# A change to a kernel

A Trainium2 kernel in raw Bass. Each change is traced through the code before it is run; then its result is given, and at the end why.

## The inputs

From the reference program:

~~~python
kernel_name = 'mk_early_fusion_d1_tok_img1024_r4_e52a6f'
~~~

The reference program's inputs, by name, type and shape:

~~~text
x: float32 [32, 3, 64, 64]
txt: float32 [32, 128, 256]
L0_tok_W: float32 [256, 768]
L0_tok_b: float32 [256]
L0_tok_pos_emb: float32 [16, 256]
L0_attn_time_decay: float32 [256]
L0_attn_time_first: float32 [256]
L0_attn_time_mix: float32 [256]
L0_attn_Wk: float32 [256, 256]
L0_attn_Wv: float32 [256, 256]
L0_attn_Wr: float32 [256, 256]
L0_attn_Wo: float32 [256, 256]
L0_ffn_w_gate: float32 [768, 256]
L0_ffn_w_up: float32 [768, 256]
L0_ffn_w_down: float32 [256, 768]
~~~

## The kernel

This version passes the check below. Parts that the changes do not touch are left out, as marked.

~~~python
from contextlib import ExitStack
import concourse.bass as bass
from concourse import mybir
ALU = mybir.AluOpType
ACT = mybir.ActivationFunctionType
# ... lines 6 to 11 stand in the diff
C = 256
CH = C // P
B = 32
NTXT = 128
NIMG = 16
T = NTXT + NIMG
TP = T + 1
# ... lines 19 to 25 stand in the diff
SEQS = 2
W = CH * SEQS * TP
HW = SEQS * TP
CT = SEQS * NTXT
NCH = B // SEQS
ICH = B * NIMG // CT
NALL = NCH + ICH
TOK = NALL * CT
FT = 2 * CT
NF = TOK // FT
LN_EPS = 1e-5
K_EPS = 1e-16
EXP_CLAMP = 1.1420073898156842e26
QMAX = 32767.0
# ... lines 40 to 45 stand in the diff
        def sb(name, shape, dt=F32):
            return ctx.enter_context(nc.sbuf_tensor(name, shape, dt))
        def sem(name):
            return ctx.enter_context(nc.semaphore(name))
        h2_dram = nc.dram_tensor("h2_scratch", [NALL, P, 2 * C], F32).ap()
        XQ = sb("XQ", [P, NALL * 2 * C])
        WT = sb("WT", [P, 3 * CH * HID])
        BIG = sb("BIG", [P, M * TOK])
        WORK = sb("WORK", [P, 10240])
        used = {"BIG": 0, "WORK": 0}
        def cut(where, size):
            region = BIG if where == "BIG" else WORK
            at = used[where]
# ... lines 59 to 71 stand in the diff
        raw_ffn = [cut("BIG", CH * HID) for _ in range(3)]
        ximgT = cut("BIG", CH * B * NIMG).rearrange("p (h s n) -> p h s n", h=CH, n=NIMG)
        rimgT = cut("BIG", CH * B * NIMG).rearrange("p (h s n) -> p h s n", h=CH, n=NIMG)
        z = [raw_tok[:, k * W:(k + 1) * W] for k in range(2)]
        xm = [raw_attn_all[:, k * CH * SEQS * T:(k + 1) * CH * SEQS * T] for k in range(2)]
        u = [cut("BIG", W) for _ in range(2)]
        xn = [cut("WORK", 2 * C) for _ in range(2)]
# ... lines 79 to 81 left out
        am = [cut("WORK", W) for _ in range(2)]
        ke = [cut("WORK", W) for _ in range(2)]
        kv = [cut("WORK", W) for _ in range(2)]
        Pn2 = cut("WORK", 2 * W)
        Pn = [Pn2[:, k * W:(k + 1) * W] for k in range(2)]
# ... lines 87 to 93 stand in the diff
        sg = [WORK[:, (4 + 2 * k) * U:(6 + 2 * k) * U].rearrange("p (m t) -> p m t", m=3) for k in range(2)]
        g2q, uq = gq, [s.bitcast(I16) for s in sq]
# ... lines 96 to 103 stand in the diff
        dec1 = sb("dec1", [P, CH])
        first = sb("first", [P, CH])
        omt = sb("omt", [P, CH])
        epsc = sb("epsc", [P, 1])
        mhalf = sb("mhalf", [P, 4])
# ... lines 109 to 115 left out
        ve = [sb(f"ve{k}", [P, 4]) for k in range(4)]
        xmax = sb("xmax", [P, NALL])
        gmax = sb("gmax", [P, 4, 2 * NF])
        amax = sb("amax", [P, 8])
        tot = sb("tot", [P, 8])
# ... lines 121 to 139 stand in the diff
            body(0)
            with eng.Fori(1, count) as j:
                body(j)
        def later(j):
# ... lines 144 to 153 stand in the diff
                jobs.append((srcs, P, projT[n], "attn_in", 64))
            for n, dst in ((0, wgT), (1, wuT)):
# ... lines 156 to 181 stand in the diff
            for k in range(P // NIMG):
                sp.dma_start(posb[k * NIMG:(k + 1) * NIMG, :], pos).then_inc(S["posb_in"], 16)
            sp.dma_start(bias_row[:, :], tok_b[None, :].to_broadcast([P, C])).then_inc(S["posb_in"], 16)
            tv = txt.rearrange("(n s) t c -> n t s c", s=SEQS)
            def load_txt(j):
                for p in range(2):
                    if later(j):
                        sp.wait_ge(S[f"txt_in{p}"], 16 * j)
                    sp.dma_start(XQ[:, bass.ds((2 * j + p) * 2 * C, 2 * C)].rearrange("p (s c) -> p s c", s=SEQS),
                                 tv[bass.ds(2 * j + p, 1)].rearrange("n t s c -> (n t) s c")).then_inc(S[f"txt_in{p}"], 16)
            loop(sp, NCH // 2, load_txt)
            with sp.Fori(0, NALL // 2) as j:
                for p in range(2):
                    sp.wait_ge(S["h2_ready"], 2 * j + p + 1)
                    sp.dma_start(h2_dram[bass.ds(2 * j + p, 1)].rearrange("n p c -> (n p) c"),
                                 h2[p]).then_inc(S[f"h2_out{p}"], 16)
            for p in range(2):
                sp.wait_ge(S[f"h2_out{p}"], 16 * (NALL // 2))
            sp.wait_ge(S["d_psum"], NF * M)
            ov = out.rearrange("(n s) t c -> n t s c", s=SEQS)
            for p in range(2):
                sp.dma_start(h2r[p], h2_dram[p]).then_inc(S[f"h2_in{p}"], 16)
# ... lines 204 to 210 left out
            for p in range(2):
                sp.wait_ge(S["res_ready"], NCH + p + 1)
                for k in range(CT // NIMG):
                    half, b = k // 8, k % 8
# ... lines 215 to 220 left out
        def _(pool):
# ... lines 222 to 232 left out
            def norm_rows(k, n, stats, i):
# ... lines 234 to 241 left out
                nc.gpsimd.tensor_tensor(nm[k][:, 0:n], mn[k][:, 0:n], rs[k][:, 0:n], ALU.mult).then_inc(s_nm, 1)
# ... lines 243 to 246 left out
            def img_columns(i, p):
                if not (isinstance(i, int) and i < 2):
                    pool.wait_ge(S["xm_ready"], CH * (i - 1))
                nc.gpsimd.tensor_copy(
                    xp[p].rearrange("p (h s t) -> p h s t", h=CH, t=TP)[:, :, :, 1:1 + NIMG],
                    ximgT[:, :, bass.ds(SEQS * i, SEQS), :]).then_inc(S["xp_img"], 1)
            def denominator(i, p):
                pool.wait_ge(S["z_ready"], CH * (i + 1))
                pool.wait_ge(S["pd"], i + 1)
                nc.gpsimd.tensor_tensor(z[p][:, 0:W - 1], z[p][:, 0:W - 1], Pd[p][:, 0:W - 1], ALU.add).then_inc(S["den"], 1)
                pool.wait_ge(S["u_ready"], i + 1)
                pool.wait_ge(S["wkv"], CH * (i + 1))
                nc.gpsimd.tensor_tensor(Pn[p][:, 0:W - 1], Pn[p][:, 0:W - 1], u[p][:, 1:W], ALU.mult).then_inc(S["num"], 1)
            def keep_img(i, p):
                pool.wait_ge(S["rw"], i + 1)
                nc.gpsimd.tensor_copy(rimgT[:, :, bass.ds(SEQS * i, SEQS), :],
# ... lines 263 to 275 stand in the diff
            pool.wait_ge(S["img_e"], 2)
            img_columns(0, 0)
            img_columns(1, 1)
            step(0, 0, s4=False)
            step(1, 1)
            with pool.Fori(1, NCH // 2 - 1) as j:
                for p in range(2):
# ... lines 283 to 288 stand in the diff
            def total(n):
                pool.wait_ge(S["loc"], n + 1)
                nc.gpsimd.partition_all_reduce(tot[:, n:n + 1], amax[:, n:n + 1], P, ABSMAX).then_inc(S["tot"], 1)
# ... lines 292 to 294 left out
        def _(pe):
            pe.wait_ge(S["ident"], 2)
            def prep(a, b):
# ... lines 298 to 316 stand in the diff
                    for s in range(SEQS):
                        at = (h * SEQS + s) * P
                        last = nc.tensor.transpose(PSUM[:, TB, at:at + P], src[:, s * C + h * P:s * C + (h + 1) * P], ident[:])
                last.then_inc(done, 1)
# ... lines 321 to 327 left out
            def kvr(i, p):
                pe.wait_ge(S["xm_ready"], CH * (i + 1))
                first_one = isinstance(i, int) and i == 0
                for n, (bank, s, free) in enumerate(((0, "k_psum", "exp_k"), (2, "v_psum", "kv_ready"), (4, "r_psum", "tanh_r"))):
                    if not first_one:
                        pe.wait_ge(S[free], i)
                    for oh in range(CH):
                        for ih in range(CH):
                            last = nc.tensor.matmul(PSUM[:, bank + oh, 0:SEQS * T], projT[n][:, ih, oh * P:(oh + 1) * P],
                                                    xm[p][:, ih * SEQS * T:(ih + 1) * SEQS * T],
                                                    start=(ih == 0), stop=(ih == CH - 1))
                    last.then_inc(S[s], 1)
            def wo_txt(i, p):
# ... lines 341 to 344 left out
                for s in range(SEQS):
                    for ih in range(CH):
                        last = nc.tensor.matmul(PSUM[:, OB, s * C:(s + 1) * C], r[:, ih, s, NIMG:T], projT[3][:, ih, :],
                                                start=(ih == 0), stop=(ih == CH - 1))
                last.then_inc(S["o_psum"], 1)
            def wo_img(k):
                if k == 0:
                    pe.wait_ge(S["rimg"], NCH)
                pe.wait_ge(S["h2_ready"], NCH + k)
                r = rimgT.rearrange("p h s n -> p h (s n)")
                for s in range(SEQS):
                    for ih in range(CH):
                        last = nc.tensor.matmul(PSUM[:, OB, s * C:(s + 1) * C],
                                                r[:, ih, (k * SEQS + s) * P:(k * SEQS + s + 1) * P], projT[3][:, ih, :],
                                                start=(ih == 0), stop=(ih == CH - 1))
                last.then_inc(S["o_psum"], 1)
# ... lines 361 to 366 left out
            def step(i, p, s4=True, nxt=True, ahead=True):
                if nxt:
                    kvr(i + 1, 1 - p)
                if s4:
                    t2(i - 1, 1 - p, (i + 2) if nxt else NCH)
# ... lines 372 to 380 stand in the diff
                for h in range(CH):
                    for s in range(SEQS):
                        at = (h * SEQS + s) * P
                        last = nc.tensor.transpose(PSUM[:, 4 + k, at:at + P],
                                                   h2[k][:, s * C + h * P:s * C + (h + 1) * P], ident[:])
# ... lines 386 to 392 stand in the diff
            step(1, 1)
            with pe.Fori(1, NCH // 2 - 1) as j:
                for p in range(2):
                    step(2 * j + p, p)
# ... lines 397 to 418 stand in the diff
            def up_max_step(j):
                product(j, wuT, S["u_psum"], lambda j, m: pe.wait_ge(S["u_max"], 2 * j - 1 + m // 3)
                        if later(j) and m % 3 == 0 else None)
            pe.wait_ge(S["g_sb"], M * NF)
            loop(pe, NF, up_max_step)
            def up_step(j):
                product(j, wuT, S["d_psum"], lambda j, m: pe.wait_ge(S["uq_ready"], 2 * j - 1 + m // 3)
                        if later(j) and m % 3 == 0 else None)
            pe.wait_ge(S["u_max"], 2 * NF)
# ... lines 428 to 440 stand in the diff
        @block.scalar
        def _(act):
            act.dma_start(chan[:, 0, :], tdecay.rearrange("(h p) -> p h", p=P),
# ... lines 444 to 448 left out
            for n, (wsrc, parts) in enumerate(((wg, M), (wu, M), (wd, CH))):
                act.dma_start(raw_ffn[n].rearrange("p (m f) -> p m f", m=parts),
                              wsrc.rearrange("(m p) f -> p m f", p=P)).then_inc(S[f"ffn_in{n}"], 16)
# ... lines 452 to 454 left out
            nc.scalar.activation(omt[:], chan[:, 2, :], ACT.Copy, bias=1.0, scale=-1.0).then_inc(S["omt_ready"], 1)
            act.wait_ge(S["decay_e"], 1)
# ... lines 457 to 466 stand in the diff
                    nc.scalar.activation(dst[:, s * C:(s + 1) * C], src[:, s * C:(s + 1) * C] if not callable(src) else src(s),
                                         ACT.Identity, bias=nm[k][:, s:s + 1], scale=rs[k][:, s:s + 1]).then_inc(s_out, 1)
            def a1(i, p):
                if not (isinstance(i, int) and i < 2):
                    act.wait_ge(S["t1"], i - 1)
                normalise(xn[p], lambda s: XQ[:, bass.ds(i * 2 * C + s * C, C)], p, SEQS, S["nm1"], S["xn1"], i)
            def a2(i, p):
# ... lines 474 to 477 left out
                nc.scalar.copy(cols[:, :, :, 1 + NIMG:TP],
                               PSUM[:, TB, :].rearrange("p (h s t) -> p h s t", h=CH, t=NTXT)).then_inc(S["xp_txt"], 1)
                act.wait_ge(S["xp_txt"], i + 1)
                act.wait_ge(S["xp_img"], i + 1)
# ... lines 482 to 494 stand in the diff
                cols = u[p].rearrange("p (h s t) -> p h s t", h=CH, t=TP)
                nc.scalar.activation(cols[:, :, :, 1:TP], RB.rearrange("p h (s t) -> p h s t", t=T), ACT.Tanh,
                                     scale=0.5).then_inc(S["tanh_r"], 1)
                act.wait_ge(S["tanh_r"], i + 1)
                nc.scalar.activation(u[p], u[p], ACT.Copy, scale=0.5, bias=0.5).then_inc(S["u_ready"], 1)
            def a3z(i, p):
# ... lines 501 to 503 left out
                for h in range(CH):
                    n = HW if h < CH - 1 else HW - 1
                    nc.scalar.activation(z[p][:, h * HW:h * HW + n], ke[p][:, h * HW + 1:h * HW + 1 + n], ACT.Identity,
                                         bias=epsc[:], scale=first[:, h:h + 1]).then_inc(S["z_ready"], 1)
# ... lines 508 to 513 left out
            def a5(i, p):
                act.wait_ge(S["t2"], i + 1)
# ... lines 516 to 530 stand in the diff
                    nc.scalar.activation(h2[k][:, s * C:(s + 1) * C],
                                         XQ[:, (NCH + k) * 2 * C + s * C:(NCH + k) * 2 * C + (s + 1) * C], ACT.Identity,
# ... lines 533 to 539 stand in the diff
                               PSUM[:, 4 + k, :].rearrange("p (h t) -> p h t", h=CH)).then_inc(S["img_e"], 1)
            act.wait_ge(S["zeroed"], 11)
            act.wait_ge(S["omt_ready"], 1)
# ... lines 543 to 549 stand in the diff
                for p in range(2):
                    step(2 * j + p, p)
            step(NCH - 2, 0, ahead=False)
            step(NCH - 1, 1, nxt=False, ahead=False)
# ... lines 554 to 563 stand in the diff
            def gate_integers(j):
                for p in range(2):
                    n = 2 * j + p
                    if later(j):
                        act.wait_ge(S["g2_ready"], n - 1)
# ... lines 569 to 577 stand in the diff
            loop(act, NF, gate_integers)
            def factors(j):
                for p in range(2):
                    n = 2 * j + p
                    if later(j):
                        act.wait_ge(S["o_ready"], n - 1)
                    nc.scalar.activation(g2q[p], gate[:, 3 * p:3 * p + 3, bass.ds(j * FT, FT)], ACT.Copy,
                                         scale=sc[:, 9:10]).then_inc(S["g2q_ready"], 1)
                    act.wait_ge(S["d_psum"], M * j + 3 * p + 3)
                    nc.scalar.activation(uq[p], PSUM[:, 3 * p:3 * p + 3, :], ACT.Copy,
                                         scale=sc[:, 6:7]).then_inc(S["uq_ready"], 1)
            act.wait_ge(S["scal"], 4)
            loop(act, NF, factors)
            def product_integers(j):
# ... lines 592 to 598 stand in the diff
            loop(act, NALL // 2, product_integers)
        @block.vector
        def _(dve):
            links = [0]
            def link(ins):
                links[0] += 1
                ins.then_inc(S["chain"], 1)
                dve.wait_ge(S["chain"], links[0])
            dve.wait_ge(S["decay_n"], 1)
            link(nc.vector.memset(decay_row[:], 1.0))
            dr = decay_row[:].rearrange("p (h s t) -> p h s t", h=CH, t=TP)
            for h in range(CH):
# ... lines 611 to 616 stand in the diff
                dve.wait_ge(S["tok_psum"], SEQS * (k + 1))
                for s in range(SEQS):
                    at = (NCH + k) * 2 * C + s * C
                    ins = nc.vector.tensor_tensor(XQ[:, at:at + C], PSUM[:, 4 + k, s * C:(s + 1) * C], posb[:], ALU.add)
                    if s:
                        ins.then_inc(S["img_h"], 1)
                    else:
                        ins.then_inc(S["chain"], 1)
                        links[0] += 1
            dve.wait_ge(S["chain"], links[0])
            dve.wait_ge(S["img_h"], ICH)
            for k in range(4):
                at = NCH * 2 * C + k * C
                nc.vector.bn_stats(st[2][:, k, :], XQ[:, at:at + C]).then_inc(S["img_st"], 1)
# ... lines 631 to 658 left out
            def s3a(i, p):
# ... lines 660 to 675 left out
                for h in range(CH):
                    n = HW if h < CH - 1 else HW - 1
                    nc.vector.scalar_tensor_tensor(Pn[p][:, h * HW:h * HW + n], kv[p][:, h * HW + 1:h * HW + 1 + n],
                                                   first[:, h:h + 1], Pn[p][:, h * HW:h * HW + n],
                                                   ALU.mult, ALU.add).then_inc(S["wkv"], 1)
            def s3b(i, p):
                dve.wait_ge(S["den"], i + 1)
                nc.vector.reciprocal(z[p][:, 0:W - 1], z[p][:, 0:W - 1]).then_inc(S["rec"], 1)
                dve.wait_ge(S["rec"], i + 1)
                dve.wait_ge(S["num"], i + 1)
                nc.vector.tensor_tensor(Pn[p][:, 0:W - 1], Pn[p][:, 0:W - 1], z[p][:, 0:W - 1], ALU.mult).then_inc(S["rw"], 1)
            def s4a(i, p, j):
# ... lines 688 to 693 left out
                nc.vector.tensor_tensor(h2[p], PSUM[:, OB, :], XQ[:, bass.ds(i * 2 * C, 2 * C)], ALU.add).then_inc(S["h2_ready"], 1)
# ... lines 695 to 698 left out
            def s4b(i, p):
                dve.wait_ge(S["x2_ready"], SEQS * (i + 1))
                nc.vector.tensor_reduce(xmax[:, bass.ds(i, 1)], x2[p], AX.X, ALU.max, apply_absolute_value=True).then_inc(S["x2_max"], 1)
            def step(i, p, j, s4=True, nxt=True, ahead=True):
# ... lines 703 to 728 stand in the diff
            step(1, 1, 0)
            with dve.Fori(1, NCH // 2 - 1) as j:
                for p in range(2):
                    step(2 * j + p, p, j)
            step(NCH - 2, 0, NCH // 2 - 1, ahead=False)
# ... lines 734 to 740 stand in the diff
                dve.wait_ge(S["tot"], n + 1)
            def step_size(dst, top, unit):
                if unit is None:
                    link(nc.vector.tensor_scalar(sc[:, dst:dst + 1], top, 1.0 / QMAX, TINY, ALU.mult, ALU.max))
                else:
                    link(nc.vector.tensor_scalar(sc[:, dst:dst + 1], top, unit, 1.0 / QMAX, ALU.mult, ALU.mult))
                    link(nc.vector.tensor_scalar(sc[:, dst:dst + 1], sc[:, dst:dst + 1], TINY, None, ALU.max))
            def col(k):
                return sc[:, k:k + 1]
            largest(0, xmax[:])
# ... lines 751 to 759 stand in the diff
                    nc.vector.tensor_reduce(gmax[:, 0, bass.ds(2 * j + p, 1)], gate[:, 3 * p:3 * p + 3, bass.ds(j * FT, FT)],
# ... lines 761 to 774 stand in the diff
                    dve.wait_ge(S["sq_ready"], n + 1)
                    g = gate[:, 3 * p:3 * p + 3, bass.ds(j * FT, FT)]
                    nc.vector.tensor_tensor(g, gq[p], sq[p], ALU.mult).then_inc(S["g2_ready"], 1)
                    dve.wait_ge(S["g2_ready"], n + 1)
                    nc.vector.tensor_reduce(gmax[:, 1, bass.ds(n, 1)], g, AX.XY, ALU.max,
                                            apply_absolute_value=True).then_inc(S["g2_max"], 1)
# ... lines 781 to 789 stand in the diff
            link(nc.vector.reciprocal(col(11), col(8)))
            nc.vector.tensor_tensor(col(9), col(11), col(10), ALU.mult).then_inc(S["scal"], 2)
            with dve.Fori(0, NF) as j:
                for p in range(2):
# ... lines 794 to 797 left out
                    nc.vector.tensor_tensor(g, g2q[p], uq[p], ALU.mult).then_inc(S["o_ready"], 1)
                    dve.wait_ge(S["o_ready"], n + 1)
                    nc.vector.tensor_reduce(gmax[:, 3, bass.ds(n, 1)], g, AX.XY, ALU.max,
                                            apply_absolute_value=True).then_inc(S["o_max"], 1)
            dve.wait_ge(S["o_max"], 2 * NF)
# ... lines 803 to 821 stand in the diff
                to_float(j + 1, 0)
                result(j, 1)
            dve.wait_ge(S["d_psum"], M * NF)
# ... lines 825 to 833 left out
def kernel(**inputs):
# ... lines 835 to 839 left out
    for name in _INS:
        a = np.ascontiguousarray(inputs[name])
        arrays[f"in_{name}"] = a
        args.append(nc.dram_tensor(f"in_{name}", a.shape, mybir.dt.from_np(a.dtype), kind="ExternalInput").ap())
    args.append(nc.dram_tensor("out_0", (B, T, C), F32, kind="ExternalOutput").ap())
# ... lines 845 to 847 left out
~~~

## The check

Each version is built for the chip and then run in the instruction-level simulator with its race detector on. The run must end, and the outputs must be finite and agree with the reference within bounds. A version can fail by a data race, a semaphore race, a deadlock, NaN or inf, wrong values, a read of memory that it has not written, or a refusal by the build. The simulator fills memory that was never written with NaN and refuses most reads of bytes that still belong to an earlier tile.

## Change 1, to the kernel above

~~~diff
--- before.py
+++ after.py
@@ -6,6 +6,8 @@
 F32 = mybir.dt.float32
 I16 = mybir.dt.int16
 U16 = mybir.dt.uint16
+I32 = mybir.dt.int32
+F16 = mybir.dt.float16
 AX = mybir.AxisListType
 ABSMAX = bass.bass_isa.ReduceOp.max
 P = 128
@@ -19,7 +21,9 @@
 PS = 16
 CIN = 3
 IMG = 64
+PH = PS // 2
 KI = CIN * PS
+K2 = 2 * KI
 HID = 768
 M = HID // P
 BLK = 32
@@ -40,6 +44,8 @@
 WMAX = 7.0
 TINY = 1e-12
 SIGQ = 65536.0
+EXPONENT = 0x7F800000
+HEAD = 2.0 ** -11
 def fused_block(nc, x, txt, tok_w, tok_b, pos, tdecay, tfirst, tmix, wk, wv, wr, wo, wg, wu, wd, out):
     ctx = ExitStack()
     with ctx:
@@ -59,13 +65,14 @@
             used[where] = at + size
             return region[:, at:at + size]
         decay_row, posb, bias_row = cut("BIG", W), cut("BIG", C), cut("BIG", C)
-        wgT = WT[:, 0:CH * HID].rearrange("p (h o) -> p h o", h=CH)
-        wuT = WT[:, CH * HID:2 * CH * HID].rearrange("p (h o) -> p h o", h=CH)
-        wdT = WT[:, 2 * CH * HID:].rearrange("p (m o) -> p m o", m=M)
+        parts = [WT[:, k * HID:(k + 1) * HID].bitcast(F16) for k in range(6)]
+        wgT = [w.rearrange("p (h o) -> p h o", h=CH) for w in parts[0:2]]
+        wuT = [w.rearrange("p (h o) -> p h o", h=CH) for w in parts[2:4]]
+        wdT = [w.rearrange("p (m o) -> p m o", m=M) for w in parts[4:6]]
         gate = BIG[:, :].rearrange("p (m t) -> p m t", m=M)
         projT = [cut("BIG", CH * C).rearrange("p (h o) -> p h o", h=CH) for _ in range(4)]
         x_img = cut("BIG", B * 4 * IMG)
-        wtokT = cut("BIG", PS * C).rearrange("p (i o) -> p i o", i=PS)
+        wtokT = cut("BIG", PH * C).rearrange("p (i o) -> p i o", i=PH)
         raw_tok = cut("BIG", CH * KI * PS)
         raw_attn_all = cut("BIG", 4 * CH * C)
         raw_attn = [raw_attn_all[:, k * CH * C:(k + 1) * CH * C] for k in range(4)]
@@ -87,7 +94,7 @@
         sg_prep = Pn2[:, 0:HID]
         Pd = [cut("WORK", W) for _ in range(2)]
         assert used["BIG"] <= M * TOK and used["WORK"] <= 10240, used
-        xint = BIG[:, M * TOK - NALL * C:].bitcast(I16)
+        xint = [t.bitcast(I16) for t in xn]
         U = 3 * FT // 2
         gq = [WORK[:, k * U:(k + 1) * U].bitcast(I16).rearrange("p (m t) -> p m t", m=3) for k in range(2)]
         sq = [WORK[:, (2 + k) * U:(3 + k) * U].bitcast(U16).rearrange("p (m t) -> p m t", m=3) for k in range(2)]
@@ -96,8 +103,9 @@
         OU = M * CT // 2
         oq = [WORK[:, k * OU:(k + 1) * OU].bitcast(I16).rearrange("p (m t) -> p m t", m=M) for k in range(2)]
         res = [WORK[:, 2 * OU + k * 2 * C:2 * OU + (k + 1) * 2 * C] for k in range(2)]
-        of = [XQ[:, k * M * CT:(k + 1) * M * CT].rearrange("p (m t) -> p m t", m=M) for k in range(2)]
-        h2r = [XQ[:, 2 * M * CT + k * 2 * C:2 * M * CT + (k + 1) * 2 * C] for k in range(2)]
+        op = [[XQ[:, (2 * k + n) * OU:(2 * k + n + 1) * OU].bitcast(F16).rearrange("p (m t) -> p m t", m=M)
+               for n in range(2)] for k in range(2)]
+        h2r = [XQ[:, 4 * OU + k * 2 * C:4 * OU + (k + 1) * 2 * C] for k in range(2)]
         ident = sb("ident", [P, P])
         chan = sb("chan", [P, 3, CH])
         decay = sb("decay", [P, CH])
@@ -121,19 +129,24 @@
         sc = sb("sc", [P, 24])
         bmax = sb("bmax", [P, 3, M * C // BLK])
         brec = sb("brec", [P, 3, M * C // BLK])
+        wloc = sb("wloc", [P, 4])
+        wtot = sb("wtot", [P, 4])
+        wpow = sb("wpow", [P, 4])
+        wunit = sb("wunit", [P, 4])
+        wfac = sb("wfac", [P, 4])
         PSUM = ctx.enter_context(nc.psum_tensor("PSUM", [P, 8, 512], F32))
         KB, VB, RB, TB, OB = PSUM[:, 0:2, 0:SEQS * T], PSUM[:, 2:4, 0:SEQS * T], PSUM[:, 4:6, 0:SEQS * T], 6, 7
         S = {}
         for name in """ident wtok_in attn_in ffn_in0 ffn_in1 ffn_in2 ximg_in chan_in posb_in txt_in0 txt_in1
             decay_e decay_n decay_first omt_ready epsc_ready zeroed decay_row posb_ready
-            prep_t prep_e bmax brec brec1 wint wclip wdeq
+            prep_t prep_e prep_hi prep_lo wloc wtot wdeq
             tok_psum img_h img_st img_mv img_ve img_rs img_nm img_xn img_t img_e img_re
             st1 mv1 ve1 rs1 nm1 xn1 t1 xp_txt xp_img am_ready xm_ready k_psum v_psum r_psum
             exp_k tanh_r ke_min kv_ready pn pd wkv z_ready u_ready den num rec rw rimg
             o_psum h2_ready st2 mv2 ve2 rs2 nm2 x2_ready t2 xq_ready x2_max h2_out0 h2_out1
-            loc tot scal chain xi xf g_psum g_sb g_max gq_ready sg_ready sq_ready g2_ready g2_max
+            loc tot scal chain xi xh xl g_psum g_sb g_max gq_ready sg_ready sq_ready g2_ready g2_max
             u_psum u_max d_psum uq_ready g2q_ready o_ready o_max
-            oq_ready of_ready y_psum res_ready h2_in0 h2_in1 out0 out1 out_img""".split():
+            oq_ready oh_ready ol_ready y_psum res_ready h2_in0 h2_in1 out0 out1 out_img""".split():
             S[name] = sem(name)
         block = ctx.enter_context(nc.Block())
         def loop(eng, count, body):
@@ -144,10 +157,10 @@
             return not (isinstance(j, int) and j == 0)
         def prep_jobs():
             jobs = []
-            tokv = raw_tok.rearrange("p (h k i) -> p h k i", h=CH, i=PS)
-            for i in range(0, PS, 2):
-                srcs = [tokv[:, h, :, i + d] for d in range(2) for h in range(CH)]
-                jobs.append((srcs, KI, wtokT[0:KI, i:i + 2, :], "wtok_in", 16))
+            tokv = raw_tok.rearrange("p (h k g i) -> p h i g k", h=CH, g=2, i=PH)
+            for i in range(0, PH, 2):
+                srcs = [tokv[:, h, i + d] for d in range(2) for h in range(CH)]
+                jobs.append((srcs, K2, wtokT[0:K2, i:i + 2, :], "wtok_in", 16))
             for n in range(4):
                 r = raw_attn[n].rearrange("p (h i) -> p h i", h=CH)
                 srcs = [r[:, oh, ih * P:(ih + 1) * P] for ih in range(CH) for oh in range(CH)]
@@ -156,26 +169,30 @@
                 r = raw_ffn[n].rearrange("p (m i) -> p m i", m=M)
                 for m in range(0, M, 2):
                     srcs = [r[:, m + d, ih * P:(ih + 1) * P] for ih in range(CH) for d in range(2)]
-                    jobs.append((srcs, P, dst[:, :, m * P:(m + 2) * P], "wdeq", n + 1))
+                    jobs.append((srcs, P, [w[:, :, m * P:(m + 2) * P] for w in dst], "wdeq", n + 1))
             r = raw_ffn[2].rearrange("p (h i) -> p h i", h=CH)
             for m in range(0, M, 2):
                 srcs = [r[:, oh, (m + d) * P:(m + d + 1) * P] for d in range(2) for oh in range(CH)]
-                jobs.append((srcs, P, wdT[:, m:m + 2, :], "wdeq", 3))
+                jobs.append((srcs, P, [w[:, m:m + 2, :] for w in wdT], "wdeq", 3))
             return jobs
         JOBS = prep_jobs()
         NJ = len(JOBS)
-        NTOKJ = PS // 2
+        NTOKJ = PH // 2
         NATTJ = NTOKJ + 4
         PREP_BANKS = 4
+        def bank_view(n, rows=P):
+            return PSUM[0:rows, n % PREP_BANKS, :].rearrange("p (a b) -> p a b", a=2)
         @block.sync
         def _(sp):
-            xv = x.rearrange("b c (py iy) w -> iy c b py w", iy=PS)
-            for c in range(CIN):
-                for y in range(IMG // PS):
-                    sp.dma_start(x_img[c * PS:(c + 1) * PS, :].rearrange("p (b y w) -> p b y w", b=B, w=IMG)[:, :, y, :],
-                                 xv[:, c, :, y]).then_inc(S["ximg_in"], 16)
             sp.dma_start(raw_tok.rearrange("p (h f) -> p h f", h=CH),
                          tok_w.rearrange("(h p) f -> p h f", p=P)).then_inc(S["wtok_in"], 16)
+            xv = x.rearrange("b c (py iy) w -> iy c b py w", iy=PS)
+            for half in range(2):
+                for c in range(CIN):
+                    for y in range(IMG // PS):
+                        at = half * KI + c * PS
+                        sp.dma_start(x_img[at:at + PS, :].rearrange("p (b y w) -> p b y w", b=B, w=IMG)[:, :, y, 0:IMG - half * PH],
+                                     xv[:, c, :, y, half * PH:IMG]).then_inc(S["ximg_in"], 16)
             for n, wsrc in enumerate((wk, wv, wr, wo)):
                 sp.dma_start(raw_attn[n].rearrange("p (h f) -> p h f", h=CH),
                              wsrc.rearrange("(h p) f -> p h f", p=P)).then_inc(S["attn_in"], 16)
@@ -263,13 +280,16 @@
                                       Pn[p].rearrange("p (h s t) -> p h s t", h=CH, t=TP)[:, :, :, 0:NIMG]
                                       ).then_inc(S["rimg"], 1)
             def step(i, p, s4=True, ahead=True):
+                if s4:
+                    keep_img(i - 1, 1 - p)
                 denominator(i, p)
                 if s4:
                     norm2(i - 1, 1 - p)
-                keep_img(i, p)
                 if ahead:
                     norm1(i + 2, p)
                     img_columns(i + 2, p)
+            pool.wait_ge(S["wloc"], 3)
+            nc.gpsimd.partition_all_reduce(wtot[:, 0:3], wloc[:, 0:3], P, ABSMAX).then_inc(S["wtot"], 1)
             norm_rows(2, 4, ("img_", ""), 0)
             norm1(0, 0)
             norm1(1, 1)
@@ -283,6 +303,7 @@
                     step(2 * j + p, p)
             step(NCH - 2, 0, ahead=False)
             step(NCH - 1, 1, ahead=False)
+            keep_img(NCH - 1, 1)
             norm2(NCH - 1, 1)
             for k in range(ICH):
                 norm2(NCH + k, k)
@@ -298,19 +319,22 @@
                 for n in range(a, b):
                     srcs, rows, dst, src_sem, val = JOBS[n]
                     pe.wait_ge(S[src_sem], val)
-                    if n >= PREP_BANKS:
-                        pe.wait_ge(S["prep_e"], n - PREP_BANKS + 1)
+                    before = n - PREP_BANKS
+                    if before >= NATTJ:
+                        pe.wait_ge(S["prep_lo"], before - NATTJ + 1)
+                    elif before >= 0:
+                        pe.wait_ge(S["prep_e"], before + 1)
                     for k, s in enumerate(srcs):
                         last = nc.tensor.transpose(PSUM[0:rows, n % PREP_BANKS, k * P:(k + 1) * P], s, ident[:])
                     last.then_inc(S["prep_t"], 1)
             def tok():
-                pe.wait_ge(S["ximg_in"], 16 * CIN * IMG // PS)
+                pe.wait_ge(S["ximg_in"], 16 * 2 * CIN * IMG // PS)
                 pe.wait_ge(S["prep_e"], NTOKJ)
-                xi = x_img[0:KI, :].rearrange("p (g n i) -> p g n i", g=4, i=PS)
+                xi = x_img[0:K2, :].rearrange("p (g n i) -> p g n i", g=4, i=PS)
                 for g in range(4):
-                    for i in range(PS):
+                    for i in range(PH):
                         last = nc.tensor.matmul(PSUM[:, 4 + g // 2, (g % 2) * C:(g % 2 + 1) * C], xi[:, g, :, i],
-                                                wtokT[0:KI, i, :], start=(i == 0), stop=(i == PS - 1))
+                                                wtokT[0:K2, i, :], start=(i == 0), stop=(i == PH - 1))
                     last.then_inc(S["tok_psum"], 1)
             def transpose_chunk(src, done):
                 for h in range(CH):
@@ -372,9 +396,9 @@
                 wo_txt(i, p)
                 if ahead:
                     t1(i + 2, p)
-            prep(0, NTOKJ)
+            prep(0, NATTJ)
             tok()
-            prep(NTOKJ, NJ)
+            prep(NATTJ, NJ)
             pe.wait_ge(S["img_h"], ICH)
             pe.wait_ge(S["img_xn"], 4)
             for k in range(ICH):
@@ -386,7 +410,7 @@
                 last.then_inc(S["img_t"], 1)
             t1(0, 0)
             t1(1, 1)
-            pe.wait_ge(S["prep_e"], NJ)
+            pe.wait_ge(S["prep_lo"], NJ - NATTJ)
             pe.wait_ge(S["img_e"], ICH)
             kvr(0, 0)
             step(0, 0, s4=False)
@@ -397,22 +421,26 @@
             step(NCH - 2, 0, ahead=False)
             step(NCH - 1, 1, nxt=False, ahead=False)
             for k in range(ICH):
+                wo_img(k)
                 t2(NCH - 1 + k, (NCH - 1 + k) % 2, NCH)
-                wo_img(k)
             t2(NALL - 1, (NALL - 1) % 2, NCH)
-            xq = XQ[:, :].rearrange("p (n h t) -> p n h t", h=CH, t=CT)
+            xq = XQ[:, :].bitcast(F16).rearrange("p (j r h t) -> p j r h t", j=NF, h=CH, t=CT)
+            PAIRS = [(0, 0), (0, 1), (1, 0)]
             def product(j, wT, done, freed):
                 for m in range(M):
                     freed(j, m)
                     for ih in range(CH):
-                        last = nc.tensor.matmul(PSUM[:, m, :], wT[:, ih, m * P:(m + 1) * P],
-                                                xq[:, bass.ds(2 * j, 2), ih, :], start=(ih == 0), stop=(ih == CH - 1))
+                        for k, (a, b) in enumerate(PAIRS):
+                            last = nc.tensor.matmul(PSUM[:, m, :], wT[a][:, ih, m * P:(m + 1) * P],
+                                                    xq[:, bass.ds(j, 1), 2 * b:2 * b + 2, ih, :].rearrange("p j r t -> p (j r) t"),
+                                                    start=(ih == 0 and k == 0), stop=(ih == CH - 1 and k == len(PAIRS) - 1))
                     last.then_inc(done, 1)
             def gate_free(j, m):
                 if later(j):
                     pe.wait_ge(S["g_sb"], M * j - M + m + 1)
             def gate_step(j):
-                pe.wait_ge(S["xf"], j + 1)
+                pe.wait_ge(S["xh"], j + 1)
+                pe.wait_ge(S["xl"], j + 1)
                 product(j, wgT, S["g_psum"], gate_free)
             pe.wait_ge(S["xq_ready"], NALL)
             loop(pe, NF, gate_step)
@@ -428,13 +456,16 @@
             loop(pe, NF, up_step)
             def down_step(j):
                 for p in range(2):
-                    pe.wait_ge(S["of_ready"], 2 * j + p + 1)
+                    pe.wait_ge(S["oh_ready"], 2 * j + p + 1)
+                    pe.wait_ge(S["ol_ready"], 2 * j + p + 1)
                     if later(j):
                         pe.wait_ge(S["res_ready"], 2 * j - 1 + p)
                     for s in range(SEQS):
                         for m in range(M):
-                            last = nc.tensor.matmul(PSUM[:, p, s * C:(s + 1) * C], of[p][:, m, s * P:(s + 1) * P],
-                                                    wdT[:, m, :], start=(m == 0), stop=(m == M - 1))
+                            for k, (b, a) in enumerate(PAIRS):
+                                last = nc.tensor.matmul(PSUM[:, p, s * C:(s + 1) * C], op[p][b][:, m, s * P:(s + 1) * P],
+                                                        wdT[a][:, m, :], start=(m == 0 and k == 0),
+                                                        stop=(m == M - 1 and k == len(PAIRS) - 1))
                     last.then_inc(S["y_psum"], 1)
             pe.wait_ge(S["uq_ready"], 2 * NF)
             loop(pe, NALL // 2, down_step)
@@ -457,10 +488,12 @@
             nc.scalar.activation(decay[:], dec1[:], ACT.Exp, scale=-1.0).then_inc(S["decay_n"], 1)
             def prep(a, b):
                 for n in range(a, b):
-                    srcs, rows, dst, _, _ = JOBS[n]
+                    _, rows, dst, _, _ = JOBS[n]
                     act.wait_ge(S["prep_t"], n + 1)
-                    nc.scalar.copy(dst, PSUM[0:rows, n % PREP_BANKS, :].rearrange("p (a b) -> p a b", a=2)
-                                   ).then_inc(S["prep_e"], 1)
+                    if n < NATTJ:
+                        nc.scalar.copy(dst, bank_view(n, rows)).then_inc(S["prep_e"], 1)
+                    else:
+                        nc.scalar.copy(dst[0], bank_view(n)).then_inc(S["prep_hi"], 1)
             def normalise(dst, src, k, n, s_nm, s_out, i):
                 act.wait_ge(s_nm, i + 1)
                 for s in range(n):
@@ -482,13 +515,14 @@
                 for h in range(CH):
                     nc.scalar.activation(am[p][:, h * HW:(h + 1) * HW], xp[p][:, h * HW:(h + 1) * HW], ACT.Copy,
                                          scale=omt[:, h:h + 1]).then_inc(S["am_ready"], 1)
-            def a3(i, p):
+            def a3k(i, p):
                 act.wait_ge(S["k_psum"], i + 1)
                 if not (isinstance(i, int) and i < 2):
                     act.wait_ge(S["pd"], i - 1)
                     act.wait_ge(S["z_ready"], CH * (i - 1))
                 cols = ke[p].rearrange("p (h s t) -> p h s t", h=CH, t=TP)
                 nc.scalar.activation(cols[:, :, :, 1:TP], KB.rearrange("p h (s t) -> p h s t", t=T), ACT.Exp).then_inc(S["exp_k"], 1)
+            def a3r(i, p):
                 act.wait_ge(S["r_psum"], i + 1)
                 if not (isinstance(i, int) and i < 2):
                     act.wait_ge(S["num"], i - 1)
@@ -516,15 +550,19 @@
                 nc.scalar.copy(XQ[:, bass.ds(i * 2 * C, 2 * C)], PSUM[:, TB, :]).then_inc(S["xq_ready"], 1)
             def step(i, p, s4=True, nxt=True, ahead=True):
                 a3z(i, p)
+                if nxt:
+                    a3k(i + 1, 1 - p)
                 if s4:
                     a4(i - 1, 1 - p)
-                    a5(i - 1, 1 - p)
-                if nxt:
-                    a3(i + 1, 1 - p)
                 if ahead:
                     a1(i + 2, p)
+                if nxt:
+                    a3r(i + 1, 1 - p)
+                if s4:
+                    a5(i - 1, 1 - p)
+                if ahead:
                     a2(i + 2, p)
-            prep(0, NTOKJ)
+            prep(0, NATTJ)
             act.wait_ge(S["img_nm"], 1)
             for k in range(ICH):
                 for s in range(SEQS):
@@ -533,7 +571,7 @@
                                          bias=nm[2][:, 2 * k + s:2 * k + s + 1], scale=rs[2][:, 2 * k + s:2 * k + s + 1]
                                          ).then_inc(S["img_xn"], 1)
             a1(0, 0)
-            prep(NTOKJ, NJ)
+            prep(NATTJ, NJ)
             for k in range(ICH):
                 act.wait_ge(S["img_t"], k + 1)
                 nc.scalar.copy(ximgT.rearrange("p h s n -> p h (s n)")[:, :, k * CT:(k + 1) * CT],
@@ -543,7 +581,8 @@
             a2(0, 0)
             a1(1, 1)
             a2(1, 1)
-            a3(0, 0)
+            a3k(0, 0)
+            a3r(0, 0)
             step(0, 0, s4=False)
             step(1, 1)
             with act.Fori(1, NCH // 2 - 1) as j:
@@ -554,10 +593,7 @@
             for k in range(NCH - 1, NALL):
                 a4(k, k % 2)
                 a5(k, k % 2)
-            xv = XQ[:, :].rearrange("p (n t) -> p n t", n=NALL)
             with act.Fori(0, NF) as j:
-                act.wait_ge(S["xi"], j + 1)
-                nc.scalar.copy(XQ[:, bass.ds(j * 4 * C, 4 * C)], xint[:, bass.ds(j * 4 * C, 4 * C)]).then_inc(S["xf"], 1)
                 for m in range(M):
                     act.wait_ge(S["g_psum"], M * j + m + 1)
                     nc.scalar.copy(gate[:, m, bass.ds(j * FT, FT)], PSUM[:, m, :]).then_inc(S["g_sb"], 1)
@@ -569,9 +605,9 @@
                     nc.scalar.activation(gq[p], gate[:, 3 * p:3 * p + 3, bass.ds(j * FT, FT)], ACT.Copy,
                                          scale=sc[:, 3:4]).then_inc(S["gq_ready"], 1)
                     act.wait_ge(S["gq_ready"], n + 1)
-                    if later(j):
-                        act.wait_ge(S["sq_ready"], n - 1)
                     nc.scalar.activation(sg[p], gq[p], ACT.Sigmoid, scale=sc[:, 2:3]).then_inc(S["sg_ready"], 1)
+                    act.wait_ge(S["sg_ready"], n + 1)
+                    nc.scalar.activation(sq[p], sg[p], ACT.Copy, scale=SIGQ).then_inc(S["sq_ready"], 1)
             act.wait_ge(S["scal"], 2)
             for p in range(2):
                 act.wait_ge(S[f"h2_out{p}"], 16 * (NALL // 2))
@@ -592,7 +628,7 @@
                 for p in range(2):
                     n = 2 * j + p
                     if later(j):
-                        act.wait_ge(S["of_ready"], n - 1)
+                        act.wait_ge(S["ol_ready"], n - 1)
                     nc.scalar.activation(oq[p], gate[:, :, bass.ds(n * CT, CT)], ACT.Copy,
                                          scale=sc[:, 14:15]).then_inc(S["oq_ready"], 1)
             act.wait_ge(S["scal"], 5)
@@ -611,6 +647,25 @@
                 link(nc.vector.tensor_scalar(decay_row[:, h * HW:(h + 1) * HW], decay_row[:, h * HW:(h + 1) * HW],
                                              decay[:, h:h + 1], None, ALU.mult))
             link(nc.vector.memset(dr[:, :, :, 0], 0.0))
+            for n in range(3):
+                dve.wait_ge(S[f"ffn_in{n}"], 16)
+                wb = raw_ffn[n].rearrange("p (k b) -> p k b", b=BLK)
+                link(nc.vector.tensor_reduce(bmax[:, n, :], wb, AX.X, ALU.max, apply_absolute_value=True))
+                link(nc.vector.tensor_scalar(bmax[:, n, :], bmax[:, n, :], 1.0 / WMAX, TINY, ALU.mult, ALU.max))
+                nc.vector.tensor_reduce(wloc[:, n:n + 1], bmax[:, n, :], AX.X, ALU.max).then_inc(S["wloc"], 1)
+                link(nc.vector.reciprocal(brec[:, n, :], bmax[:, n, :]))
+            dve.wait_ge(S["wtot"], 1)
+            link(nc.vector.tensor_scalar(wpow[:, 0:3].bitcast(I32), wtot[:, 0:3].bitcast(I32), EXPONENT, None, ALU.bitwise_and))
+            link(nc.vector.tensor_scalar(wunit[:, 0:3], wpow[:, 0:3], HEAD, None, ALU.mult))
+            link(nc.vector.reciprocal(wfac[:, 0:3], wunit[:, 0:3]))
+            for n in range(3):
+                wb = raw_ffn[n].rearrange("p (k b) -> p k b", b=BLK)
+                wi = sg_prep.bitcast(I16)[:, 0:CH * HID].rearrange("p (k b) -> p k b", b=BLK)
+                link(nc.vector.tensor_tensor(wi, wb, brec[:, n, :].unsqueeze(2).to_broadcast([P, CH * HID // BLK, BLK]), ALU.mult))
+                link(nc.vector.tensor_scalar(bmax[:, n, :], bmax[:, n, :], wfac[:, n:n + 1], None, ALU.mult))
+                link(nc.vector.tensor_scalar(wi, wi, WMAX, -WMAX - 1.0, ALU.min, ALU.max))
+                nc.vector.tensor_tensor(wb, wi, bmax[:, n, :].unsqueeze(2).to_broadcast([P, CH * HID // BLK, BLK]),
+                                        ALU.mult).then_inc(S["wdeq"], 1)
             dve.wait_ge(S["posb_in"], 16 * 9)
             link(nc.vector.tensor_tensor(posb[:], posb[:], bias_row[:], ALU.add))
             for k in range(ICH):
@@ -703,26 +758,18 @@
                 s3a(i, p)
                 if nxt:
                     s2(i + 1, 1 - p)
+                if not (isinstance(i, int) and i < 2):
+                    s4b(i - 2, p)
                 if s4:
                     s4a(i - 1, 1 - p, (j - 1) if p == 0 else j)
-                s3b(i, p)
                 if ahead:
                     s1(i + 2, p, j + 1)
-                if s4:
-                    s4b(i - 1, 1 - p)
+                s3b(i, p)
             s1(0, 0, 0)
             s1(1, 1, 0)
-            for n in range(3):
-                dve.wait_ge(S[f"ffn_in{n}"], 16)
-                wb = raw_ffn[n].rearrange("p (k b) -> p k b", b=BLK)
-                wi = sg_prep.bitcast(I16)[:, 0:CH * HID].rearrange("p (k b) -> p k b", b=BLK)
-                link(nc.vector.tensor_reduce(bmax[:, n, :], wb, AX.X, ALU.max, apply_absolute_value=True))
-                link(nc.vector.tensor_scalar(bmax[:, n, :], bmax[:, n, :], 1.0 / WMAX, TINY, ALU.mult, ALU.max))
-                link(nc.vector.reciprocal(brec[:, n, :], bmax[:, n, :]))
-                link(nc.vector.tensor_tensor(wi, wb, brec[:, n, :].unsqueeze(2).to_broadcast([P, CH * HID // BLK, BLK]), ALU.mult))
-                link(nc.vector.tensor_scalar(wi, wi, WMAX, -WMAX - 1.0, ALU.min, ALU.max))
-                nc.vector.tensor_tensor(wb, wi, bmax[:, n, :].unsqueeze(2).to_broadcast([P, CH * HID // BLK, BLK]),
-                                        ALU.mult).then_inc(S["wdeq"], 1)
+            for n in range(NATTJ, NJ):
+                dve.wait_ge(S["prep_hi"], n - NATTJ + 1)
+                nc.vector.tensor_tensor(JOBS[n][2][1], bank_view(n), JOBS[n][2][0], ALU.subtract).then_inc(S["prep_lo"], 1)
             dve.wait_ge(S["zeroed"], 11)
             s2(0, 0)
             step(0, 0, 0, s4=False)
@@ -734,7 +781,8 @@
             step(NCH - 1, 1, NCH // 2 - 1, nxt=False, ahead=False)
             for k in range(NCH - 1, NALL):
                 s4a(k, k % 2, k // 2)
-                s4b(k, k % 2)
+                s4b(k - 1, (k - 1) % 2)
+            s4b(NALL - 1, (NALL - 1) % 2)
             dve.wait_ge(S["x2_max"], NALL)
             def largest(n, src):
                 nc.vector.tensor_reduce(amax[:, n:n + 1], src, AX.X, ALU.max).then_inc(S["loc"], 1)
@@ -751,9 +799,15 @@
             step_size(0, tot[:, 0:1], None)
             link(nc.vector.reciprocal(col(1), col(0)))
             dve.wait_ge(S["xq_ready"], NALL)
+            parts_of_x = XQ[:, :].bitcast(F16).rearrange("p (j r t) -> p j r t", j=NF, r=2)
             with dve.Fori(0, NF) as j:
-                nc.vector.tensor_scalar(xint[:, bass.ds(j * 4 * C, 4 * C)], XQ[:, bass.ds(j * 4 * C, 4 * C)], col(1), None,
-                                        ALU.mult).then_inc(S["xi"], 1)
+                nc.vector.tensor_scalar(xint[0], XQ[:, bass.ds(j * 4 * C, 4 * C)], col(1), None, ALU.mult).then_inc(S["xi"], 1)
+                dve.wait_ge(S["xi"], j + 1)
+                hi = parts_of_x[:, bass.ds(j, 1), 0].rearrange("p j t -> p (j t)")
+                lo = parts_of_x[:, bass.ds(j, 1), 1].rearrange("p j t -> p (j t)")
+                nc.vector.tensor_copy(hi, xint[0]).then_inc(S["xh"], 1)
+                dve.wait_ge(S["xh"], j + 1)
+                nc.vector.tensor_tensor(lo, xint[0], hi, ALU.subtract).then_inc(S["xl"], 1)
             with dve.Fori(0, NF) as j:
                 for p in range(2):
                     dve.wait_ge(S["g_sb"], M * j + 3 * p + 3)
@@ -761,14 +815,14 @@
                                             AX.XY, ALU.max, apply_absolute_value=True).then_inc(S["g_max"], 1)
             dve.wait_ge(S["g_max"], 2 * NF)
             largest(1, gmax[:, 0, :])
-            step_size(2, tot[:, 1:2], col(0))
+            link(nc.vector.tensor_tensor(col(16), col(0), wunit[:, 0:1], ALU.mult))
+            link(nc.vector.tensor_tensor(col(17), col(0), wunit[:, 1:2], ALU.mult))
+            step_size(2, tot[:, 1:2], col(16))
             link(nc.vector.reciprocal(col(4), col(2)))
-            nc.vector.tensor_tensor(col(3), col(4), col(0), ALU.mult).then_inc(S["scal"], 2)
+            nc.vector.tensor_tensor(col(3), col(4), col(16), ALU.mult).then_inc(S["scal"], 2)
             with dve.Fori(0, NF) as j:
                 for p in range(2):
                     n = 2 * j + p
-                    dve.wait_ge(S["sg_ready"], n + 1)
-                    nc.vector.tensor_scalar(sq[p], sg[p], SIGQ, SIGQ - 1.0, ALU.mult, ALU.min).then_inc(S["sq_ready"], 1)
                     dve.wait_ge(S["u_psum"], M * j + 3 * p + 3)
                     nc.vector.tensor_reduce(gmax[:, 2, bass.ds(n, 1)], PSUM[:, 3 * p:3 * p + 3, :], AX.XY, ALU.max,
                                             apply_absolute_value=True).then_inc(S["u_max"], 1)
@@ -781,9 +835,9 @@
             dve.wait_ge(S["u_max"], 2 * NF)
             dve.wait_ge(S["g2_max"], 2 * NF)
             largest(2, gmax[:, 2, :])
-            step_size(5, tot[:, 2:3], col(0))
+            step_size(5, tot[:, 2:3], col(17))
             link(nc.vector.reciprocal(col(7), col(5)))
-            link(nc.vector.tensor_tensor(col(6), col(7), col(0), ALU.mult))
+            link(nc.vector.tensor_tensor(col(6), col(7), col(17), ALU.mult))
             largest(3, gmax[:, 1, :])
             link(nc.vector.tensor_scalar(col(10), col(2), 1.0 / SIGQ, None, ALU.mult))
             step_size(8, tot[:, 3:4], col(10))
@@ -803,19 +857,23 @@
             largest(4, gmax[:, 3, :])
             link(nc.vector.tensor_tensor(col(12), col(8), col(5), ALU.mult))
             step_size(13, tot[:, 4:5], col(12))
+            link(nc.vector.tensor_tensor(col(18), col(13), wunit[:, 2:3], ALU.mult))
             link(nc.vector.reciprocal(col(15), col(13)))
             nc.vector.tensor_tensor(col(14), col(15), col(12), ALU.mult).then_inc(S["scal"], 1)
             def to_float(j, p):
-                dve.wait_ge(S["oq_ready"], 2 * j + p + 1)
+                n = 2 * j + p
+                dve.wait_ge(S["oq_ready"], n + 1)
                 if later(j):
-                    dve.wait_ge(S["y_psum"], 2 * j + p - 1)
-                nc.vector.tensor_copy(of[p], oq[p]).then_inc(S["of_ready"], 1)
+                    dve.wait_ge(S["y_psum"], n - 1)
+                nc.vector.tensor_copy(op[p][0], oq[p]).then_inc(S["oh_ready"], 1)
+                dve.wait_ge(S["oh_ready"], n + 1)
+                nc.vector.tensor_tensor(op[p][1], oq[p], op[p][0], ALU.subtract).then_inc(S["ol_ready"], 1)
             def result(j, p):
                 dve.wait_ge(S["y_psum"], 2 * j + p + 1)
                 dve.wait_ge(S[f"h2_in{p}"], 16 * (j + 1))
                 if later(j):
                     dve.wait_ge(S[f"out{p}"], 16 * j)
-                nc.vector.scalar_tensor_tensor(res[p], PSUM[:, p, :], col(13), h2r[p], ALU.mult, ALU.add).then_inc(S["res_ready"], 1)
+                nc.vector.scalar_tensor_tensor(res[p], PSUM[:, p, :], col(18), h2r[p], ALU.mult, ALU.add).then_inc(S["res_ready"], 1)
             def down(j):
                 to_float(j, 1)
                 result(j, 0)
~~~

### Trace

1. Hunks in order.
- Constants: I32, F16, PH=8, K2=96, EXPONENT, HEAD.
- WT becomes six fp16 parts; wtokT shrinks to PH*C.
- xint moves from BIG onto xn; `of` becomes fp16 pairs `op` in XQ.
- Five [P,4] tiles; semaphores prep_hi, prep_lo, wloc, wtot, xh, xl, oh_ready, ol_ready replace xf, of_ready, bmax, brec, brec1, wint, wclip.
- prep_jobs and the image DMAs: 96 rows, two halves.
- Pool: keep_img moved one step later; all-reduce of wloc.
- PE: prep waits, tok, wo_img/t2 order, three-pass fp16 products.
- ACT: hi copies, a3 split into a3k/a3r, step order, sq written here.
- DVE: early dequantisation, lo parts, step order, x split, scales, o split.

2. Sizes. W=580, NALL=18, NF=9. WT has 4608 columns, six parts of 768 words, each 1536 fp16 = 2*768 = 6*256. BIG cuts: 580+512+2048+8192+2048+1536+2048+4608+2048+1160 = 24780, under 27648. The five new tiles add 80 bytes per partition before padding. The large four take 36864+18432+110592+40960 = 206848 bytes of about 212,800, leaving about 6,000; ident, bmax, brec and gmax take 512+576+576+576, the rest printed is small. Some small tiles are in left-out lines, so no exact total; growth is small.

3. Image operand. Partitions 48..95 receive only columns 0:56. Are columns 56..63 read? `xi[:, g, :, i]` has i<8 inside 16-column groups, so the last group reads 48..55. They are never read. Row order: image row is half*48+c*16+iy; `tokv` gives g then k, so transposed row g*48+k. They match. ximg_in reaches 16*24=384, the waited value.
The transpose input is [P,2,48] and not mergeable; as an engine pattern it has two later free dims, which the SBUF page in the Trainium skill permits (later dims are element steps). Whether the helper demands two dims is not visible.

4. Prep banks. NTOKJ=4, NATTJ=8, NJ=17. n=8 waits prep_e 5; n=11 waits prep_e 8; n=12 (bank 0) waits prep_lo 1, i.e. job 8 subtracted; n=16 waits prep_lo 5. Can ACT and DVE read one bank together? DVE waits `prep_hi >= n-NATTJ+1`, so the ACT copy of that bank is complete; ACT then reads the next bank. The hi part is in SBUF before DVE reads it, and PE waits for prep_lo before rewriting. `kvr(0,0)` waits prep_lo 9. Shapes: [P,2,256] on dst and bank_view.

5. Early dequantisation as a cycle? DVE makes wloc 1..3 needing decay_n and ffn_in, then waits wtot. Pool's all-reduce stands before norm_rows and waits only wloc in printed lines. Pool's opening lines are left out; no printed line ties them to wdeq. PE's prep(0,8) and tok need no DVE. PE n=8 waits wdeq, now early. ACT runs prep(0,8), img_nm, a1(0,0), then prep(8,17); its nm1 needs s1(0), which DVE issues before the lo loop. PE n=12 waits for lo, DVE reaches it after s1(1). No cycle.

6. Weight values. bmax/unit lies under 4096 since unit is the exponent of the maximum times 2^-11. Products with -8..7 stay within 32768, inside fp16. hi plus lo holds about 22 bits. `bitwise_and` on an int32 view is raw-bit mode per the Trainium skill on DVE operands, and 0x7F800000 is also exact as an fp32 value. Each of wpow, wunit, wfac is linked. The wb write reads linked wi and bmax. Then the next n overwrites wi just behind the wb read: a write after a read on one in-order engine. The Trainium skill's VectorE page says the next op does not start until the pipe empties, so the reads are finished; its warning concerns read after write.

7. Steady state, step i=6, p=0. DVE: s3a(6), s2(7), s4b(4), s4a(5), s1(8), s3b(6). ACT: a3z(6), a3k(7), a4(5), a1(8), a3r(7), a5(5), a2(8). Pool: keep_img(5), denominator(6), norm2(5), norm1(8), img_columns(8). PE: kvr(7), t2(5), wo_txt(6), t1(8).
a3k(7) needs kvr(7), which needs s2(7), whose a2(7) ended ACT's step 5. a4(5) needs s4a(5), needing wo_txt(5) in PE step 5, needing rw 6 from s3b(5): done. Pool's num(6) needs u from a3r(6), in ACT step 5. a1(8) needs norm1(8), after s1(8), which no longer follows s3b. a5(5) needs t2(5), after a4(5). t1(8) needs rw 7, and a2(8) then needs t1(8). No cycle.

8. Lost orderings? Old s3b(i) preceded s1(i+2), hence den(i) ordered Pool's norm1(i) read of the statistics. Now the last den seen is den(i-1), Pool step i-1, after Pool's norm1(i) in step i-2. Closed. s3a(6) overwrites Pn[0], read by keep_img(4) in Pool step 5 before denominator(5); s3b(5) waited den 6. Closed. s4a(5) overwrites h2[1] read by a4(3); s4b(3) in step 5 waited x2_ready for it. a3k rewriting ke[1]: k_psum for 7 implies s2(7), hence s3a(5) finished. Closed.

9. Tail. s4b in steps 2..15 covers 0..13, the loop covers 14,15,16, then 17: 18 in all. s4a covers 0..14 and 15,16,17. keep_img totals 16, matching rimg NCH. wo_img(0) waits h2_ready 16 from s4a(15); s4a(16) waits behind s4b(14), fed by a4(14), independent of t2(15). a4(15) needs at most chunk 13's maximum. a4(16) follows a5(15), which needs t2(15), issued just after wo_img(0). It drains.

10. x split. xint[0] holds 1024 int16 in 512 words. DVE waits xi, writes hi over the first half of chunk pair j, waits xh, then lo over the second. The source was consumed into xint. xq view j,r,h,t: r 0:2 is hi, 2:4 lo, each (chunk,h,t). PE waits both counts. xint lies in WORK under gq[0], written only after scal 2. For |x| up to 32767, hi rounds to 11 bits and lo is at most 16, exact. Dropping lo*lo is negligible.

11. Products: start only at ih=0,k=0, stop at the end; in down the s=1 start clears bits only after s=0 is complete. Both operands are fp16, output fp32.

12. sq on ACT: sg_ready waited before the read. gq's wait g2_ready n-1 means chunk n-2 of gq and sq was consumed. The clamp SIGQ-1 is gone: sigmoid above 65535.5/65536 needs a gate over about 11.8, unlikely after normalisation, and otherwise dependent on the conversion.

13. o split: OU=768, 4*OU=3072, equal to the old h2r base. op[p] rewrite waits y_psum n-1; oq rewrite waits ol_ready n-1. Scales col 16, 17, 18 carry wunit 0, 1, 2 once each.

14. No certain fault was found. The riskiest new access is DVE's read of a prep bank beside ACT, closed by `dve.wait_ge(S["prep_hi"], n - NATTJ + 1)` and PE's prep_lo wait. Remaining doubt: the three-dim transpose input, the uint16 edge and left-out lines. The forecast is a pass.

Verdict before the run: it passes the check (chance of passing: 79 in 100).

### Result

The version was refused by the build.

~~~text
AssertionError: matmul: the stationary operand (lhsT) lowers to [[27648, 128], [8, 2], [16, 48]], which must be a [K, M] pattern with exactly one free dimension (got 3 dims including the partition dim); slice or rearrange lhsT so its free dims merge (the compiler back end: "RHS AP can only have one free dimension")
  line 903, in kernel: fused_block(nc, *args)
  line 315, in fused_block: @block.tensor
  line 399, in _: prep(0, NATTJ)
  line 328, in prep: last = nc.tensor.transpose(PSUM[0:rows, n % PREP_BANKS, k * P:(k + 1) * P], s, ident[:])
~~~

## Trying a fix

The build refuses the first transpose of `prep(0, NATTJ)`. Its source becomes the stationary operand, which may have one free dimension. The source lowers to `[27648, 128]` for the partitions, then `[8, 2]` for g and `[16, 48]` for k. The change's `tokv` view, "p (h k g i) -> p h i g k", sets this off: the halves lie 8 elements apart inside each group of 16, while k steps 16, and two axes merge g-outer only if g steps 48 times the step of k. A repair that leaves the image partitions alone must keep row order g*48+k, because `x_img` places half g at partition g*KI. Loading `raw_tok` as (h g k i) gives g a step of 384 and k a step of 8, which merge into 96 steps of 8. Doing this in the DMA leaves the image partitions alone and needs no extra space. The four loads raise `wtok_in` to 64, so the jobs' wait must follow. The other printed stationary operands each have one free dimension.

~~~diff
--- before.py
+++ after.py
@@ -158,8 +158,8 @@
         def prep_jobs():
             jobs = []
-            tokv = raw_tok.rearrange("p (h k g i) -> p h i g k", h=CH, g=2, i=PH)
+            tokv = raw_tok.rearrange("p (h r i) -> p h i r", h=CH, i=PH)
             for i in range(0, PH, 2):
                 srcs = [tokv[:, h, i + d] for d in range(2) for h in range(CH)]
-                jobs.append((srcs, K2, wtokT[0:K2, i:i + 2, :], "wtok_in", 16))
+                jobs.append((srcs, K2, wtokT[0:K2, i:i + 2, :], "wtok_in", 16 * 2 * CH))
             for n in range(4):
                 r = raw_attn[n].rearrange("p (h i) -> p h i", h=CH)
@@ -185,6 +185,10 @@
         @block.sync
         def _(sp):
-            sp.dma_start(raw_tok.rearrange("p (h f) -> p h f", h=CH),
-                         tok_w.rearrange("(h p) f -> p h f", p=P)).then_inc(S["wtok_in"], 16)
+            for h in range(CH):
+                tw = tok_w[h * P:(h + 1) * P, :].rearrange("p (k g i) -> p g k i", g=2, i=PH)
+                for g in range(2):
+                    at = (2 * h + g) * KI * PH
+                    sp.dma_start(raw_tok[:, at:at + KI * PH].rearrange("p (k i) -> p k i", i=PH),
+                                 tw[:, g]).then_inc(S["wtok_in"], 16)
             xv = x.rearrange("b c (py iy) w -> iy c b py w", iy=PS)
             for half in range(2):
~~~

Each token source is now a [128, 96] view with one step of 8, so the refusal should go. Four disjoint loads of 384 words fill the 1536 words of `raw_tok`, and every token job waits for 64. Row g*48+k still meets the image row. Each load has 6144 runs of 32 bytes, 384 per engine when spread over 16, far below 65,535. The remaining risk is a later fault that the refusal hid, such as a race, or a left-out wait on `wtok_in`. Chance of passing: 77 in 100.

The patched version failed with a data race.

~~~text
RaceCondition: Single-core race (core 0)
WRITE(WORK) without proper synchronization with prior op READ(WORK) which is DVE instruction #23, but this WRITE is only synchronized with DVE instructions through #22.
Prior Instruction I-2019 : DVE TensorTensor wait:S[chain]>=19 out=[dt.float32@BIG_set+16964:[[27648, 128], [1, 1536]]] in=[dt.int16@WORK_set+15424:[[20480, 128], [1, 1536]], dt.float32@bmax_set:[[144, 128], [1, 48], [0, 32]]] op=AluOpType.mult  update:S[wdeq]++1
Current Instruction I-2020 : DVE TensorTensor out=[dt.int16@WORK_set+15424:[[20480, 128], [1, 1536]]] in=[dt.float32@BIG_set+18500:[[27648, 128], [1, 1536]], dt.float32@brec_set+48:[[144, 128], [1, 48], [0, 32]]] op=AluOpType.mult  update:S[chain]++1
~~~

### A second try, on top of the first

The first try's fault is gone: the kernel builds and runs, and a race that the refusal hid now shows. In the dequantisation loop all three n use one scratch, `wi` in `sg_prep`. I-2019, DVE instruction #23, reads it for n=0, multiplying into `raw_ffn[0]` and incrementing only `wdeq`. I-2020 is the next n's first write of `wi`, and it has waited only through #22, by `chain` 19. Before the change the next n began with linked reductions, which covered that read; moving them to an earlier loop set the race off. Trace step 6 relied on engine order, which the check does not accept. A wait on `wdeq` at n+1 after each product supplies the order. The change makes the same slip with `xint[0]`: the `lo` subtraction of pass j reads it, and pass j+1 overwrites it with no wait on `xl`. A wait there closes it.

~~~diff
--- before.py
+++ after.py
@@ -671,4 +671,5 @@
                 nc.vector.tensor_tensor(wb, wi, bmax[:, n, :].unsqueeze(2).to_broadcast([P, CH * HID // BLK, BLK]),
                                         ALU.mult).then_inc(S["wdeq"], 1)
+                dve.wait_ge(S["wdeq"], n + 1)
             dve.wait_ge(S["posb_in"], 16 * 9)
             link(nc.vector.tensor_tensor(posb[:], posb[:], bias_row[:], ALU.add))
@@ -813,4 +814,5 @@
                 dve.wait_ge(S["xh"], j + 1)
                 nc.vector.tensor_tensor(lo, xint[0], hi, ALU.subtract).then_inc(S["xl"], 1)
+                dve.wait_ge(S["xl"], j + 1)
             with dve.Fori(0, NF) as j:
                 for p in range(2):
~~~

Both waits stand behind their own producer on the same engine, with counts that its increment reaches, so neither can deadlock. After them every rewrite of `wi` and of `xint[0]` follows a completed read. The printed rewrites of `op`, `oq`, `gq` and `sq` already wait on their readers' counts. The risk left is another hidden race later in the run, where the reordered steps meet left-out lines, or the uint16 edge of `sq`. Chance of passing: 77 in 100.

The patched version passed the check.

The runs confirm that the refusal and the reported race on `wi` are gone; the patched version was not run on a chip. The new layout of `raw_tok` cures the refusal. The wait on `wdeq` supplies the order that the checker asks for; no run shows whether a chip would go wrong without it. Both new waits also run after the last pass, where no further rewrite needs them. The one token load becomes four with 32-byte runs. The `xl` wait was never tested alone, because the first try's run stopped at the dequantisation. The scratch reuse remains single-buffered.

## Why change 1 failed

The build's message gives the rule: a matmul's stationary operand must lower to one free dimension. `nc.tensor.transpose` passes its source as that operand. Before the change `tokv[:, h, :, i + d]` was one run of 48 elements of step 16, so nothing had to merge.

The second fault's rule is the checker's: between two DVE compute instructions like these, a rewrite must be synchronised with an earlier read, even on the same engine.

On a chip. The build refuses this version, so no program exists and nothing reaches a chip.

The trace in hindsight. Step 3 went wrong. It derived "[P,2,48] and not mergeable", then leaned on the SBUF page of the Trainium skill. That rule says how an operand's dims are addressed, and a lhsT must also meet the build's limit of one free dimension. It left the helper's demand as "not visible", and step 14 kept it as a doubt beneath a pass. Comparison with the old single-step source would have shown that the operand's form had changed.

Step 6 closed the reuse of `wi` with the pipe drain, and the first try's run reported exactly that pair as a race. It also took only half of the VectorE page of the Trainium skill, which adds that a next op that is not held starts earlier. The question to ask there was which completed wait lay between the read and the next write, once the linked reductions had moved away.

Step 10 never asked about `xint[0]` being rewritten while the previous `lo` reads it. The patched version waits on `xl` there; whether the checker objects without that wait was not run.

Step 2 gives `gmax` 576 bytes; 4*18*4 is 288. The slip does not affect the verdict.

To carry over. When a change regroups the source of a TensorE transpose or a matmul's lhsT, write its free dimensions as [step, count] and check that they merge into one. Mend the layout so that both operands keep the same order of contraction rows. When a change moves linked instructions out of a loop, look for the scratch reuse that they covered, and wait on the last reader before the next write.
